# A change to a kernel

A Trainium2 kernel in raw Bass. Each change is traced through the code before it is run; then its result is given, and at the end why.

## The inputs

From the reference program:

~~~python
kernel_name = 'mk_seq_postln_d2_jaxref_r8_7caa44'
~~~

The reference program's inputs, by name, type and shape:

~~~text
L0_attn_x: float32 [4, 512, 128]
L0_attn_W_qkv: float32 [128, 384]
L0_attn_b_qkv: float32 [384]
L0_attn_W_out: float32 [128, 128]
L0_attn_b_out: float32 [128]
L0_ffn_w_gate: float32 [16, 128]
L0_ffn_w1_e: float32 [16, 64, 128]
L0_ffn_w3_e: float32 [16, 64, 128]
L0_ffn_w2_e: float32 [16, 128, 64]
L0_ffn_w1_s: float32 [128, 128]
L0_ffn_w3_s: float32 [128, 128]
L0_ffn_w2_s: float32 [128, 128]
L1_attn_Wq: float32 [128, 128]
L1_attn_bq: float32 [128]
L1_attn_Wk: float32 [128, 128]
L1_attn_bk: float32 [128]
L1_attn_Wv: float32 [128, 128]
L1_attn_bv: float32 [128]
L1_attn_Wo: float32 [128, 128]
L1_attn_bo: float32 [128]
L1_attn_random_matrix: float32 [8, 32]
L1_ffn_W: float32 [128, 128]
L1_ffn_b: float32 [128]
L1_ffn_R: float32 [8, 128]
L1_ffn_A: float32 [8, 16, 128]
L1_ffn_B: float32 [8, 128, 16]
~~~

## The kernel

This version passes the check below. Parts that the changes do not touch are left out, as marked.

~~~python
from collections import defaultdict
from contextlib import ExitStack
import numpy as np
import concourse.bass as bass
from concourse import mybir
P = 128
F32 = mybir.dt.float32
BF16 = mybir.dt.bfloat16
ALU = mybir.AluOpType
ACT = mybir.ActivationFunctionType
X = mybir.AxisListType.X
NB, T, D = 4, 512, 128
NT = T // P
H, DH = 16, 8
HG = 4
NG = H // HG
GROUPS = NB * NG
UNITS = GROUPS * HG * NT
LOOK = 24
KROW = 9 * DH
SROW = KROW + 3
E0, F0, EP = 16, 64, 8
PAIRS = EP + 1
E1, R1 = 8, 16
M1 = 32
HV = DH + 1
KVC = HG * HV
LN_EPS = 1e-5
TWO_ONES = float(np.array([0x3F803F80], np.uint32).view(np.float32)[0])
EARLY = dict(w_kq=4 * D, b_rope=4, cos=T, sin=T, w_v=D, ident=P, bv_row=D)
LATE = dict(w_out=D, bout_row=D, wg=E0, w1s=D, w3s=D, w2s=D, reset16=NT * E0, reset8=NT * E1, w1=E0 * F0, w3=E0 * F0,
            w2=EP * D, wq=D, wk=D, bqk=2, rbd=H * M1 // 2, wv1=D, bv1_row=D, mask=KVC, wo1=D, bo1_row=D,
            lr=E1, la=E1 * R1, lw=D, lb=D, lb_row=D)
LATE_PARTS = (("w_out", "reset8"), ("w1", "w1"), ("w3", "w3"), ("w2", "w2"), ("wq", "lb_row"))
def columns(widths):
    at, out = 0, {}
    for name, n in widths.items():
        out[name] = (at, at + n)
        at += n
    return out, at
EARLY_AT, EARLY_N = columns(EARLY)
LATE_AT, LATE_N = columns(LATE)
TEMPLATE = ((5, "heads", 0), (6, "heads", 1), (7, "heads", 2), (8, "heads", 3), (10, "attnT", 0), (12, "proj", 0),
            (15, "norm0", 0), (18, "resT", 0), (19, "gate", 0), (27, "combine", 0),
            (52, "chunk", 0), (54, "norm1", 0), (58, "x2T", 0), (59, "kT", 0), (60, "qT", 0), (61, "V", 0),
            (62, "K", 0), (63, "Kv", 0), (64, "K", 1), (65, "Kv", 1), (66, "Q", 0), (67, "Qv", 0), (67, "KV", 0),
            (68, "Q", 1), (69, "Qv", 1), (71, "O", 0), (72, "O", 1), (75, "AT", 0), (77, "Y1", 0), (80, "norm2", 0),
            (83, "x3T", 0), (92, "lg", 0), (104, "ghT", 0), (106, "Y2", 0), (109, "norm3", 0), (110, "save", 0))
def walk_of_work():
    at = defaultdict(list)
    for b in range(NB):
        own, base = HG * NT * NG * b, HG * NT * NG * (b + 1)
        if b == 1:
            for off, kind, i in ((-22, "rope", 0), (-21, "rope", 1), (-20, "rope", 2), (-19, "rope", 3), (-10, "split", 0),
                                 (-4, "split", 1), (-3, "store", 0), (3, "store", 1), (8, "val", 0)):
                at[off].append((kind, b, i))
        if b >= 2:
            for off, kind, i in ((11, "rope", 0), (12, "rope", 1), (13, "rope", 2), (14, "rope", 3), (15, "val", 0),
                                 (16, "split", 0), (19, "split", 1), (20, "store", 0), (24, "store", 1)):
                at[own - 64 + off].append((kind, b, i))
        if b:
            for g in range(NG):
                at[own - 64 + 27 + 16 * g].append(("stacks", b, g))
        at[own + 20].append(("bout", b, 0))
        for off, kind, i in TEMPLATE:
            at[base + off].append((kind, b, i))
        for k in range(PAIRS):
            g = base + (23 + 3 * k if k else 20)
            at[g].append(("G", b, k))
            at[g + 1].append(("U", b, k))
            if k:
                at[g + 2].append(("D", b, k - 1))
                at[g + 2].append(("C", b, k))
        at[base + 51].append(("D", b, EP))
    for i, t in enumerate((1, 3, 8, 11, 13)):
        at[t].append(("late", 0, i))
    order = []
    for t in range(-LOOK, max(at) + 1):
        if 0 <= t < UNITS:
            order.append(("S", t, 0))
        u = t + LOOK
        if u < UNITS:
            order.append(("M", u, 0))
            if u % 16 == 15:
                order.append(("mx", u // 16, 0))
        if u % 16 == 2 and 16 <= u < UNITS + 16:
            order.append(("max", u // 16 - 1, 0))
        if t % 4 == 2 and 6 <= t <= UNITS + 2:
            order.append(("PV", t // 4 - 1, 0))
        if t % 16 == 3 and 16 < t < UNITS + 16:
            order.append(("OU", t // 16 - 1, 0))
        order += sorted(at[t], key=lambda s: s[0] not in ("G", "U", "C", "D"))
        order.append(("step", t, 0))
    return order
def program(nc, x_in, xT_in, early_in, late_in, sel_in, identb_in, stack_dram, out):
    with ExitStack() as ctx:
        def sb(name, shape, dt=F32):
            return ctx.enter_context(nc.sbuf_tensor(name, shape, dt))
        def sem(name):
            return ctx.enter_context(nc.semaphore(name))
# ... lines 101 to 107 left out
        xT = sb("xT", [P, NB * T])
        res = sb("res", [P, NB * NT, D])
# ... lines 110 to 112 left out
        QS = sb("QS", [P, H, T], BF16)
        KS = sb("KS", [P, H, T], BF16)
        VA = sb("VA", [P, 2, NT, H, HV])
        probs = sb("probs", [P, 2, HG, T])
        OU = sb("OU", [P, NG, T])
# ... lines 118 to 123 left out
        attnT = sb("attnT", [P, 2, T])
        stats = sb("stats", [P, NT, 6])
        mv = sb("mv", [P, NB, NT, 2])
        var = sb("var", [P, NB, NT])
        rstd = sb("rstd", [P, NB, NT])
        minus_half = sb("minus_half", [P, NT])
        warm = sb("warm", [P, 1])
        rt = sb("rt", [P, 20, NT * E0])
        cT = sb("cT", [3 * E0, NB, T], BF16)
        cparts = sb("cparts", [P, NT, 3 * E0], BF16)
        gate_s = sb("gate_s", [P, 2, T])
        hid = sb("hid", [P, 3, T])
        kT = sb("kT", [P, T])
        qT = sb("qT", [P, T])
        eneg = sb("eneg", [P, 2, T])
        KF = sb("KF", [P, NT, H * M1])
        QF = sb("QF", [P, NG, T])
        VK = sb("VK", [P, NT, H, HV])
        KVB = sb("KVB", [P, NG, KVC])
# ... lines 143 to 146 left out
        ghT = sb("ghT", [P, T])
        psum = ctx.enter_context(nc.psum_tensor("psum", [P, 8, 512], F32))
        ps = [psum[:, i, :] for i in range(8)]
        PVB, YB = 4, 5
        rope_ld, table_ld, early_ld, x_ld, res_ld, identb_ld, sel_ld, init_pool, init_dve = (
            sem(n) for n in ("rope_ld", "table_ld", "early_ld", "x_ld", "res_ld", "identb_ld", "sel_ld", "init_pool",
                             "init_dve"))
# ... lines 154 to 165 left out
        resT_done, x2T_done, x3T_done, kT_done, qT_done = (
            sem(n) for n in ("resT_done", "x2T_done", "x3T_done", "kT_done", "qT_done"))
        sum_done = [sem(f"sum_done{k}") for k in range(4)]
        stat_done = [sem(f"stat_done{k}") for k in range(4)]
        res_done = [sem(f"res_done{k}") for k in range(4)]
        bias_done = [sem(f"bias_done{k}") for k in range(4)]
        expneg_done, cparts_done, cT_done = (sem(n) for n in ("expneg_done", "cparts_done", "cT_done"))
        tanh_done, gated_done, prod_done, hid_done, down_done = (
            sem(n) for n in ("tanh_done", "gated_done", "prod_done", "hid_done", "down_done"))
        dve_chain, pool_chain, act_chain = (sem(n) for n in ("dve_chain", "pool_chain", "act_chain"))
        exp1_done, feat_done, vk_done, kvb_done = (sem(n) for n in ("exp1_done", "feat_done", "vk_done", "kvb_done"))
        lh_done, lsub_done, lexp_done, gh_done, ghT_done, stored = (
            sem(n) for n in ("lh_done", "lsub_done", "lexp_done", "gh_done", "ghT_done", "stored"))
        order = walk_of_work()
        prologue = [("rope", 0, m) for m in range(4)] + [("val", 0, 0)]
        ONE_BANK = ("rope", "val", "max", "heads", "attnT", "proj", "resT", "gate", "combine", "G", "U", "C", "x2T", "kT",
                    "qT", "V", "KV", "O", "AT", "Y1", "x3T", "ghT", "Y2")
        TWO_BANKS = {"K": ("Ka", "Kb"), "Q": ("Qa", "Qb"), "lg": ("lg", "lh")}
        UNCOUNTED = ("S", "M", "OU", "y")
        uses = [[] for _ in range(8)]
        spare, given = [5, 6, 7], 0
        for kind, b, i in prologue + order:
# ... lines 188 to 220 left out
        def bank_of(u):
            return ps[turn[u][0]]
        def wait_free(eng, u):
            bank, n = turn[u]
            if n:
                eng.wait_ge(*read_out(uses[bank][n - 1]))
        def wait_full(eng, u):
            bank, n = turn[u]
            eng.wait_ge(ps_full[bank], n + 1 - sum(v[0] in UNCOUNTED for v in uses[bank][:n]))
        def fullness(u):
            return ps_full[turn[u][0]]
        ADDED = {"proj": 0, "chunk": 1, "Y1": 2, "Y2": 3}
        sums = [(ADDED[kind], b) for kind, b, i in order if kind in ADDED]
        def z_of(k, b):
            return z[:, sums.index((k, b)) % 3, :, :]
        LATE_NEEDS = {k: i for i, (a, e) in enumerate(LATE_PARTS) for k in LATE if LATE_AT[a][0] <= LATE_AT[k][0] <= LATE_AT[e][0]}
        def wait_late(eng, name):
            eng.wait_ge(late_ld[LATE_NEEDS[name]], 16)
        block = ctx.enter_context(nc.Block())
        @block.sync
        def _(sp):
# ... lines 242 to 247 left out
            def store_group(b, i, g):
                src = parts[32 * g:32 * (g + 1), i, :, :]
                for n in range(3):
                    if i == 0:
                        dst = stack_dram[b, 0, g, 24 * n:24 * (n + 1)].rearrange("(p d) j t -> p (d j) t", p=3)
                    else:
                        dst = stack_dram[b, 1, g].rearrange("(p n d) j t -> p n (d j) t", p=3, n=3)[:, n]
                    sp.dma_start(dst.rearrange("p c t -> c p t"), src).then_inc(stack_st[g], 16)
            def load_group(b, g):
                sp.wait_ge(stack_st[g], 96 * (b + 1))
                if b:
                    sp.wait_ge(s_full, 64 * (b - 1) + 16 * (g + 1))
                else:
                    sp.wait_ge(init_pool, 2)
                for i in range(2):
                    dst = (KS, QS)[i][0:KROW, HG * g:HG * (g + 1), :].rearrange("r h t -> r (h t)")
                    sp.dma_start(dst, stack_dram[b, i, g].rearrange("r j t -> r (j t)")).then_inc(qk_ld[g], 16)
            def load_max(G):
                sp.wait_ge(maxp_done, G + 1)
                if G >= NG:
                    sp.wait_ge(s_full, 16 * (G - NG + 1))
                g = G % NG
                for i in range(3):
                    dst = QS[KROW + i:KROW + i + 1, HG * g:HG * (g + 1), :]
                    sp.dma_start(dst.rearrange("i h (q t) -> i (h q) t", q=NT), maxp[16 * i:16 * (i + 1), G % 2, :])\
                        .then_inc(maxrow_ld[G % 2], 16)
            sp.wait_ge(split_done[0], 3)
            store_group(0, 0, 0)
            sp.wait_ge(split_done[1], 3)
            store_group(0, 1, 0)
            for g in range(NG):
                if g + 1 < NG:
                    store_group(0, 0, g + 1)
                    store_group(0, 1, g + 1)
                load_group(0, g)
            sp.dma_start(xT[:, 2 * T:], xT_in[:, 2 * T:]).then_inc(x_ld, 16)
            sp.dma_start(res[:, :, :], x_in.rearrange("(n p) d -> p n d", p=P)).then_inc(res_ld, 16)
            for kind, b, i in order:
                if kind == "max":
# ... lines 287 to 298 left out
                if kind == "save":
                    sp.wait_ge(res_done[3], b + 1)
                    sp.dma_start(out[b * T:(b + 1) * T, :].rearrange("(n p) d -> p n d", p=P),
                                 res[:, b * NT:(b + 1) * NT, :]).then_inc(stored, 16)
            sp.wait_ge(stored, 16 * NB)
        @block.gpsimd
        def _(pool):
            G_ = nc.gpsimd
            n = [0]
            def link(ins):
                n[0] += 1
                ins.then_inc(pool_chain, 1)
                pool.wait_ge(pool_chain, n[0])
            def tt(o, a, b, op):
                return G_.tensor_tensor(out=o, in0=a, in1=b, op=op)
            def rope_split(b, i):
                v = rot[:, 2 * i, :]
                pool.wait_ge(rot_done, 4 * (b - 1) + 2 * i + 2)
                link(tt(v, v, c_["cos"], ALU.mult))
                link(tt(rot[:, 2 * i + 1, :], rot[:, 2 * i + 1, :], c_["sin"], ALU.mult))
                link(tt(v, v, rot[:, 2 * i + 1, :], ALU.add))
                for g in range(NG):
                    pool.wait_ge(stack_st[g], 96 * b)
                G_.tensor_scalar(parts[:, i, 0, :], v, 1.0, None, ALU.mult).then_inc(split_done[i], 1)
            def rest_split(b, i):
                v = rot[:, 2 * i, :]
                pool.wait_ge(split_done[i], 3 * b + 1)
                link(tt(v, v, parts[:, i, 0, :], ALU.subtract))
                G_.tensor_scalar(parts[:, i, 1, :], v, 1.0, None, ALU.mult).then_inc(split_done[i], 1)
                pool.wait_ge(split_done[i], 3 * b + 2)
                tt(parts[:, i, 2, :], v, parts[:, i, 1, :], ALU.subtract).then_inc(split_done[i], 1)
            def split_max(G):
                o = mpart[:, G % 2, :]
                v = negmax[:, G % 4, :]
                pool.wait_ge(sm_free, 16 * (G + 1))
                if G >= 2:
                    wait_full(pool, ("max", G - 2, 0))
                link(G_.tensor_scalar(o[:, 0:16], v, 1.0, None, ALU.mult))
                link(tt(mrest[:, :], v, o[:, 0:16], ALU.subtract))
                link(G_.tensor_scalar(o[:, 16:32], mrest[:, :], 1.0, None, ALU.mult))
                tt(o[:, 32:48], mrest[:, :], o[:, 16:32], ALU.subtract).then_inc(mpart_done, 1)
            def normalise(k, b):
                pool.wait_ge(stat_done[k], b + 1)
                link(G_.tensor_scalar(var[:, b, :], mv[:, b, :, 1], LN_EPS, None, ALU.add))
                link(tt(rstd[:, b, :], var[:, b, :], minus_half[:, :], ALU.pow))
                for t in range(NT):
                    ins = G_.tensor_scalar(res[:, b * NT + t, :], z_of(k, b)[:, t, :], mv[:, b, t, 0:1],
                                           rstd[:, b, t:t + 1], ALU.subtract, ALU.mult)
                ins.then_inc(res_done[k], 1)
            def add_row(name, k, b):
                v = res[:, b * NT:(b + 1) * NT, :]
                tt(v, v, c_[name].unsqueeze(1).to_broadcast([P, NT, D]), ALU.add).then_inc(bias_done[k], 1)
            G_.memset(minus_half[:, :], -0.5).then_inc(init_pool, 1)
            pool.wait_ge(init_pool, 1)
            G_.memset(KS[64:96, :, :].rearrange("p h t -> p (h t)").bitcast(F32), TWO_ONES).then_inc(init_pool, 1)
            pool.wait_ge(init_pool, 2)
            G_.memset(VA[:, :, :, :, DH:HV], 1.0).then_inc(init_pool, 1)
            G_.memset(VK[:, :, :, DH:HV], 1.0).then_inc(init_pool, 1)
            pool.wait_ge(init_pool, 4)
            pool.wait_ge(table_ld, 16)
            for kind, b, i in order:
                if kind == "mx":
                    split_max(b)
                if kind == "rope" and i % 2 == 1:
# ... lines 363 to 367 left out
                    wait_late(pool, "bout_row")
                    add_row("bout_row", 0, b)
                if kind in ("norm0", "norm1", "norm2", "norm3"):
                    normalise(int(kind[4]), b)
                if kind == "x2T":
                    pool.wait_ge(x2T_done, b + 1)
                    wait_late(pool, "bo1_row")
# ... lines 375 to 379 left out
        def _(pe):
            mm = nc.tensor.matmul
            tr = nc.tensor.transpose
            def scores_for_max(u):
                G, i = divmod(u, HG * NT)
                b, g = divmod(G, NG)
                h, qt = HG * g + i // NT, i % NT
                if i == 0:
                    pe.wait_ge(qk_ld[g], 32 * (b + 1))
                if u >= 2:
                    pe.wait_ge(sm_free, u - 1)
                mm(ps[2 + u % 2][:, :], QS[0:KROW, h, qt * P:(qt + 1) * P], KS[0:KROW, h, :],
                   start=True, stop=True).then_inc(sm_full, 1)
            def scores(t):
                n, j = divmod(t, HG)
                G, kt = divmod(n, NT)
                h = HG * (G % NG) + j
                if t % 16 == 0:
                    pe.wait_ge(maxrow_ld[G % 2], 48 * (G // 2 + 1))
                if t >= 2:
                    pe.wait_ge(exp_done, t - 1)
                mm(ps[t % 2][:, :], KS[0:SROW, h, kt * P:(kt + 1) * P], QS[0:SROW, h, :],
                   start=True, stop=True).then_inc(s_full, 1)
# ... lines 403 to 418 left out
            def features(b, i):
                for half, u in enumerate((("Ka", b, i), ("Kb", b, i))):
                    wait_free(pe, u)
                rows = (slice(0, 64), slice(64, 128))
                for t in range(2):
                    for half, u in enumerate((("Ka", b, i), ("Kb", b, i))):
                        k = slice((2 * i + t) * P, (2 * i + t + 1) * P)
                        ins = mm(bank_of(u)[:, t * 256:(t + 1) * 256], kT[rows[half], k], c_["rbd"][rows[half], :],
                                 start=True, stop=True, tile_position=(64 * half, 0))
                        if t == 1:
                            ins.then_inc(fullness(u), 1)
            def query_features(b, i):
                for half, u in enumerate((("Qa", b, i), ("Qb", b, i))):
                    wait_free(pe, u)
                rows = (slice(0, 64), slice(64, 128))
                for half, u in enumerate((("Qa", b, i), ("Qb", b, i))):
                    mm(bank_of(u)[:, :], c_["rbd"][rows[half], i * P:(i + 1) * P], qT[rows[half], :],
                       start=True, stop=True, tile_position=(64 * half, 0)).then_inc(fullness(u), 1)
            def down(b, k):
                pe.wait_ge(hid_done, PAIRS * b + k + 1)
                u = ("y", b, 0)
                if k == 0:
                    wait_free(pe, u)
                w2 = c_["w2"][:, (k - 1) * D:k * D] if k else c_["w2s"]
                for t in range(NT):
                    last_ = mm(bank_of(u)[:, t * D:(t + 1) * D], hid[:, (PAIRS * b + k) % 3, t * P:(t + 1) * P], w2,
                               start=(k == 0 and t == 0), stop=(k == EP and t == NT - 1), skip_group_check=True)
                last_.then_inc(down_done, 1)
            def one_bank(kind, b, i):
# ... lines 448 to 450 left out
                def tile_of(t):
                    return xT[:, b * T + t * P:b * T + (t + 1) * P]
                def cols(t, n_=P):
                    return o[:, t * n_:(t + 1) * n_]
# ... lines 455 to 480 left out
                if kind in ("resT", "x2T", "x3T"):
                    pe.wait_ge(res_done[("resT", "x2T", "x3T").index(kind)], b + 1)
                    for t in range(NT):
                        last_ = tr(cols(t), res[:, b * NT + t, :], ident)
                if kind == "gate":
                    pe.wait_ge(resT_done, b + 1)
                    for t in range(NT):
                        last_ = mm(cols(t, E0), tile_of(t), c_["wg"], start=True, stop=True)
# ... lines 489 to 492 left out
                if kind in ("G", "U"):
                    name = {"G": "w1", "U": "w3"}[kind]
                    wait_late(pe, name)
                    wt = c_[name][:, (i - 1) * 2 * F0:i * 2 * F0] if i else c_[name + "s"]
                    last_ = mm(o[:, :], wt, x, start=True, stop=True)
                if kind == "C":
                    if i == 1:
# ... lines 500 to 543 left out
            def logits(b):
                pe.wait_ge(x3T_done, b + 1)
                for kind, name, n_ in (("lg", "lr", E1), ("lh", "la", P)):
                    u = (kind, b, 0)
                    wait_free(pe, u)
                    for t in range(NT):
                        last_ = mm(bank_of(u)[:, t * n_:(t + 1) * n_], xT[:, b * T + t * P:b * T + (t + 1) * P], c_[name],
                                   start=True, stop=True)
                    last_.then_inc(fullness(u), 1)
# ... lines 553 to 579 left out
        def _(act):
            fn = nc.scalar.activation
            n = [0]
            def exps(t):
                n_, j = divmod(t, HG)
                act.wait_ge(s_full, t + 1)
                if n_ >= 2:
                    act.wait_ge(pv_done, n_ - 1)
                fn(probs[:, n_ % 2, j, :], ps[t % 2][:, :], ACT.Exp, scale=float(DH) ** -0.5).then_inc(exp_done, 1)
            def outputs(G):
                b, g = divmod(G, NG)
                act.wait_ge(pv_done, NT * (G + 1))
                if b and g == 0:
                    wait_full(act, ("heads", b - 1, 3))
                fn(OU[:, g, :], ps[PVB][:, :], ACT.Copy).then_inc(o_evac, 1)
            def exp_below_zero(kind, b, i):
                pair = ((kind + "a", b, i), (kind + "b", b, i))
                first = 8 * b + 4 * (kind == "Q") + 2 * i
                for half, u in enumerate(pair):
                    wait_full(act, u)
                    if first + half >= 2:
                        act.wait_ge(feat_done, first + half - 1)
                    fn(eneg[:, half, :], bank_of(u)[:, :], ACT.Relu, scale=-1.0).then_inc(act_chain, 1)
                    n[0] += 1
                for half, u in enumerate(pair):
                    act.wait_ge(act_chain, n[0] - 1 + half)
                    fn(eneg[:, half, :], eneg[:, half, :], ACT.Exp, scale=-1.0).then_inc(exp1_done, 1)
            act.wait_ge(init_pool, 1)
            fn(warm[:, :], minus_half[:, 0:1], ACT.Exp)
            for kind, b, i in order:
                u = (kind, b, i)
                if kind == "S":
                    exps(b)
                if kind == "OU":
                    outputs(b)
                if kind == "rope":
                    wait_full(act, u)
                    if b >= 2:
                        act.wait_ge(split_done[i // 2], 3 * b)
                    fn(rot[:, i, :], bank_of(u)[:, :], ACT.Identity, bias=c_["b_rope"][:, i:i + 1]).then_inc(rot_done, 1)
                if kind == "max":
                    wait_full(act, u)
                    if b >= 2:
                        act.wait_ge(maxrow_ld[b % 2], 48 * (b // 2))
                    fn(maxp[:, b % 2, :], bank_of(u)[0:48, 0:P], ACT.Copy).then_inc(maxp_done, 1)
                if kind == "attnT":
                    wait_full(act, u)
                    if b:
                        wait_full(act, ("proj", b - 1, 0))
                    fn(attnT[:, 0, :], bank_of(u)[:, :], ACT.Copy).then_inc(attnT_done, 1)
                if kind == "AT":
                    wait_full(act, u)
                    if b:
                        wait_full(act, ("Y1", b - 1, 0))
                    fn(attnT[:, 1, :], bank_of(u)[:, :], ACT.Copy).then_inc(attnT1_done, 1)
                if kind in ("resT", "x2T", "x3T"):
                    wait_full(act, u)
                    if kind == "x2T":
                        act.wait_ge(down_done, (b + 1) * PAIRS)
                    fn(xT[:, b * T:(b + 1) * T], bank_of(u)[:, :], ACT.Copy)\
                        .then_inc({"resT": resT_done, "x2T": x2T_done, "x3T": x3T_done}[kind], 1)
                if kind == "gate":
                    wait_full(act, u)
                    if b:
                        act.wait_ge(cparts_done, b)
                    fn(rt[:, 0, :], bank_of(u)[:, 0:NT * E0], ACT.Exp, scale=-1.0).then_inc(expneg_done, 1)
                if kind == "combine":
                    wait_full(act, u)
                    fn(cT[:, b, :], bank_of(u)[0:3 * E0, :], ACT.Copy).then_inc(cT_done, 1)
                if kind == "G":
                    at = PAIRS * b + i
                    wait_full(act, u)
                    if at >= 2:
                        act.wait_ge(hid_done, at - 1)
                    fn(gate_s[:, at % 2, :], bank_of(u)[:, :], ACT.Tanh, scale=0.5).then_inc(tanh_done, 1)
                if kind in ("kT", "qT"):
                    wait_full(act, u)
                    tile, done, col, user = (kT, kT_done, 0, ("Kb", b - 1, 1)) if kind == "kT" else \
                        (qT, qT_done, 1, ("Qb", b - 1, 1))
                    if b:
                        wait_full(act, user)
                    fn(tile[:, :], bank_of(u)[:, :], ACT.Identity, bias=c_["bqk"][:, col:col + 1]).then_inc(done, 1)
                if kind in ("K", "Q"):
                    exp_below_zero(kind, b, i)
                if kind == "lg":
                    act.wait_ge(lsub_done, b + 1)
                    if b:
                        act.wait_ge(gh_done, b)
                    fn(rl[:, 1, :], rl[:, 0, :], ACT.Exp).then_inc(lexp_done, 1)
                    wait_full(act, ("lh", b, 0))
                    if b:
                        wait_full(act, ("ghT", b - 1, 0))
                    fn(gh[:, :, :].rearrange("p n d -> p (n d)"), bank_of(("lh", b, 0))[:, :], ACT.Copy).then_inc(lh_done, 1)
                if kind == "ghT":
                    wait_full(act, u)
                    if b:
                        wait_full(act, ("Y2", b - 1, 0))
                    fn(ghT[:, :], bank_of(u)[:, :], ACT.Copy).then_inc(ghT_done, 1)
        @block.vector
        def _(dve):
            V = nc.vector
            n = [0]
            def link(ins):
                n[0] += 1
                ins.then_inc(dve_chain, 1)
                dve.wait_ge(dve_chain, n[0])
            def after(ins):
                n[0] += 1
                at = n[0]
                ins.then_inc(dve_chain, 1)
                yield
                dve.wait_ge(dve_chain, at)
            urgent, routing = [], []
            def step(count):
                for _ in range(count):
                    while urgent or routing:
                        chain = urgent or routing
                        if next(chain[0], "end") != "end":
                            break
                        chain.pop(0)
            def finish(everything=False):
                while urgent or everything and routing:
                    step(1)
            def tt(o, a, b, op):
                return V.tensor_tensor(out=o, in0=a, in1=b, op=op)
            def r3(k, e, tile=rt):
                return tile[:, k, 0:NT * e].rearrange("p (t e) -> p t e", e=e)
            def add_residual(k, b, y):
                dve.wait_ge(*((res_done[0] if k == 1 else bias_done[k]), b + 1))
                at = sums.index((k, b))
                if at >= 3:
                    k_, b_ = sums[at - 3]
                    dve.wait_ge(res_done[k_], b_ + 1)
                tt(z_of(k, b), y.rearrange("p (t d) -> p t d", d=D), res[:, b * NT:(b + 1) * NT, :], ALU.add)\
                    .then_inc(sum_done[k], 1)
            stats_used = []
            def statistics(k, b):
                dve.wait_ge(sum_done[k], b + 1)
                if stats_used:
                    dve.wait_ge(*stats_used[-1])
                stats_used.append((stat_done[k], b + 1))
                if k:
                    dve.wait_ge(res_done[k - 1], b + 1)
                for t in range(NT):
                    ins = V.bn_stats(stats[:, t, :], z_of(k, b)[:, t, :])
                    if t < NT - 1:
                        yield
                yield from after(ins)
                for t in range(NT):
                    ins = V.bn_aggr(mv[:, b, t, :], stats[:, t, :])
                ins.then_inc(stat_done[k], 1)
                yield
            def top(tile, vals, m8, k, e, at, reset):
                thr = m8[:, :, k - 1:k].to_broadcast([P, NT, e])
                gt, eq, inc, le = (r3(at + i, e, tile) for i in range(4))
                cnt = tile[:, at + 4, 0:NT]
                tt(eq, vals, thr, ALU.is_equal)
                yield from after(tt(gt, vals, thr, ALU.is_gt))
                V.tensor_tensor_scan(tile[:, at + 2, 0:NT * e], c_[reset], tile[:, at + 1, 0:NT * e], 0.0, ALU.mult, ALU.add)
                yield from after(V.reduce_sum(cnt, gt, X))
                yield from after(V.tensor_scalar(cnt, cnt, -1.0, float(k), ALU.mult, ALU.add))
                yield from after(tt(le, inc, cnt.unsqueeze(2).to_broadcast([P, NT, e]), ALU.is_le))
                yield from after(tt(eq, eq, le, ALU.mult))
                yield from after(tt(gt, gt, eq, ALU.add))
            def route(a):
                dve.wait_ge(expneg_done, a + 1)
                s = r3(1, E0)
                yield from after(V.tensor_scalar(rt[:, 0, :], rt[:, 0, :], 1.0, None, ALU.add))
                yield from after(V.reciprocal(rt[:, 1, :], rt[:, 0, :]))
                sg = rt[:, 1, :].rearrange("p (g e) -> p g e", e=4)
                pr = rt[:, 2:4, :].rearrange("p a n -> p (a n)")[:, 0:96].rearrange("p (g e) -> p g e", e=6)
                tt(pr[:, :, 0:3], sg[:, :, 0:3], sg[:, :, 1:4], ALU.add)
                tt(pr[:, :, 3:5], sg[:, :, 0:2], sg[:, :, 2:4], ALU.add)
                gs = r3(4, 8)
                V.memset(gs[:, :, 4:8], -1.0)
                yield from after(tt(pr[:, :, 5:6], sg[:, :, 0:1], sg[:, :, 3:4], ALU.add))
                yield from after(V.tensor_reduce(out=gs[:, :, 0:4], in_=pr.rearrange("p (t g) e -> p t g e", g=4), axis=X,
                                                 op=ALU.max))
                m8 = r3(5, 8)
                for t in range(NT):
                    ins = V.max(m8[:, t, :], gs[:, t, :])
                yield from after(ins)
                yield from top(rt, gs, m8, 2, 8, 6, "reset8")
                allow = r3(6, 8)[:, :, 0:4]
                am1 = r3(11, 4)
                V.tensor_scalar(am1, allow, -1.0, None, ALU.add)
                mk = rt[:, 12, :].rearrange("p (t g e) -> p t g e", g=4, e=4)
                s44 = rt[:, 1, :].rearrange("p (t g e) -> p t g e", g=4, e=4)
                yield from after(tt(mk, s44, allow.unsqueeze(3).to_broadcast([P, NT, 4, 4]), ALU.mult))
                yield from after(tt(mk, mk, am1.unsqueeze(3).to_broadcast([P, NT, 4, 4]), ALU.add))
                masked = r3(12, E0)
                for t in range(NT):
                    ins = V.max(m8[:, t, :], masked[:, t, :])
                yield from after(ins)
                yield from top(rt, masked, m8, 4, E0, 13, "reset16")
                w = r3(18, E0)
                yield from after(tt(w, s, r3(13, E0), ALU.mult))
                tot = rt[:, 19, 0:NT]
                yield from after(V.reduce_sum(tot, w, X))
                yield from after(V.tensor_scalar(tot, tot, 1e-6, None, ALU.add))
                yield from after(V.reciprocal(tot, tot))
                yield from after(tt(w, w, tot.unsqueeze(2).to_broadcast([P, NT, E0]), ALU.mult))
                if a:
                    wait_full(dve, ("combine", a - 1, 0))
                yield from after(V.tensor_copy(cparts[:, :, 0:E0], w))
                yield from after(tt(w, w, cparts[:, :, 0:E0], ALU.subtract))
                yield from after(V.tensor_copy(cparts[:, :, E0:2 * E0], w))
                tt(cparts[:, :, 2 * E0:], w, cparts[:, :, E0:2 * E0], ALU.subtract).then_inc(cparts_done, 1)
                yield
# ... lines 789 to 809 left out
            def reduce_scores(u):
                G, i = divmod(u, HG * NT)
                dve.wait_ge(sm_full, u + 1)
                if i == 0 and G >= 4:
                    dve.wait_ge(mpart_done, G - 3)
                V.tensor_reduce(out=negmax[:, G % 4, i:i + 1], in_=ps[2 + u % 2][:, :], axis=X, op=ALU.max,
                                negate=True).then_inc(sm_free, 1)
            def first_rope(u):
                m = u[2]
                wait_full(dve, u)
                if m == 0:
                    dve.wait_ge(table_ld, 16)
                V.scalar_tensor_tensor(out=rot[:, m, :], in0=bank_of(u)[:, :], scalar=c_["b_rope"][:, m:m + 1],
                                       in1=c_["cos"] if m % 2 == 0 else c_["sin"],
                                       op0=ALU.add, op1=ALU.mult).then_inc(rot0_done, 1)
                if m % 2:
                    dve.wait_ge(rot0_done, m + 1)
                    i = m // 2
                    v = rot[:, m - 1, :]
                    link(tt(v, v, rot[:, m, :], ALU.add))
                    V.tensor_copy(parts[:, i, 0, :], v).then_inc(split_done[i], 1)
                    dve.wait_ge(split_done[i], 1)
                    link(tt(v, v, parts[:, i, 0, :], ALU.subtract))
                    V.tensor_copy(parts[:, i, 1, :], v).then_inc(split_done[i], 1)
                    dve.wait_ge(split_done[i], 2)
                    tt(parts[:, i, 2, :], v, parts[:, i, 1, :], ALU.subtract).then_inc(split_done[i], 1)
            def new_values(b):
                u = ("val", b, 0)
                wait_full(dve, u)
                if b >= 2:
                    dve.wait_ge(pv_done, NG * NT * (b - 1))
                tt(VA[:, b % 2, :, :, 0:DH], bank_of(u)[:, :].rearrange("p (t h d) -> p t h d", t=NT, d=DH),
                   c_["bv_row"].rearrange("p (h d) -> p h d", d=DH).unsqueeze(1).to_broadcast([P, NT, H, DH]),
                   ALU.add).then_inc(v_done, 1)
            def gated(b, k):
                at = PAIRS * b + k
                h_ = gate_s[:, at % 2, :]
                dve.wait_ge(tanh_done, at + 1)
                V.scalar_tensor_tensor(out=h_, in0=h_, scalar=1.0, in1=bank_of(("G", b, k))[:, :],
                                       op0=ALU.add, op1=ALU.mult).then_inc(gated_done, 1)
                step(1)
                wait_full(dve, ("U", b, k))
                dve.wait_ge(gated_done, at + 1)
                if k:
                    tt(h_, h_, bank_of(("U", b, k))[:, :], ALU.mult).then_inc(prod_done, 1)
                else:
                    if at >= 3:
                        dve.wait_ge(down_done, at - 2)
                    V.scalar_tensor_tensor(out=hid[:, at % 3, :], in0=h_, scalar=0.5, in1=bank_of(("U", b, k))[:, :],
                                           op0=ALU.mult, op1=ALU.mult).then_inc(hid_done, 1)
            def weighed(b, k):
                at = PAIRS * b + k
                dve.wait_ge(prod_done, EP * b + k)
                wait_full(dve, ("C", b, k))
                if at >= 3:
                    dve.wait_ge(down_done, at - 2)
                tt(hid[:, at % 3, :], gate_s[:, at % 2, :], bank_of(("C", b, k))[:, :], ALU.mult).then_inc(hid_done, 1)
            def above_zero(kind, b, i):
                first = 8 * b + 4 * (kind == "Q") + 2 * i
                for half in range(2):
                    u = (kind + "ab"[half], b, i)
                    dve.wait_ge(exp1_done, first + half + 1)
                    if b and i == 0 and half == 0:
                        wait_full(dve, ("KV", b - 1, 0) if kind == "K" else ("O", b - 1, 1))
                    if kind == "K":
                        o = KF[:, 2 * i:2 * i + 2, half * 256:(half + 1) * 256]
                        e, v = (a.rearrange("p (t f) -> p t f", t=2) for a in (eneg[:, half, :], bank_of(u)))
                    else:
                        o, e, v = QF[:, 2 * half + i, :], eneg[:, half, :], bank_of(u)[:, :]
                    V.scalar_tensor_tensor(out=o, in0=v, scalar=0.0, in1=e, op0=ALU.max, op1=ALU.add)\
                        .then_inc(feat_done, 1)
                    step(1)
            V.memset(ps[PVB][:, :], 0.0).then_inc(init_dve, 1)
            for s in prologue:
                if s[0] == "rope":
                    first_rope(s)
                else:
                    dve.wait_ge(early_ld, 16)
                    new_values(0)
            for kind, b, i in order:
                u = (kind, b, i)
                if kind == "M":
                    reduce_scores(b)
                if kind == "step":
                    step(6 if routing else 3)
                if kind == "val":
                    new_values(b)
                if kind == "heads":
                    wait_full(dve, u)
                    if b and i == 0:
                        wait_full(dve, ("attnT", b - 1, 0))
                    v = bank_of(u)[:, :].rearrange("p (h c) -> p h c", c=32)
                    link(V.reciprocal(rden[:, i, :], v[:, :, DH]))
                    tt(attn[:, 0, i, :].rearrange("p (h d) -> p h d", d=DH), v[:, :, 0:DH],
                       rden[:, i, :].unsqueeze(2).to_broadcast([P, H, DH]), ALU.mult).then_inc(attn_done, 1)
                if kind in ("proj", "Y1", "Y2"):
                    wait_full(dve, u)
# ... lines 907 to 909 left out
                    dve.wait_ge(down_done, (b + 1) * PAIRS)
                    add_residual(1, b, ps[YB][:, :])
                    urgent.append(statistics(1, b))
                if kind in ("norm0", "norm1", "norm2", "norm3", "combine", "ghT"):
                    finish(kind in ("combine", "ghT"))
                if kind == "gate":
                    wait_late(dve, "reset16")
                    routing.append(route(b))
# ... lines 918 to 921 left out
                if kind == "V":
                    wait_full(dve, u)
                    if b:
                        wait_full(dve, ("KV", b - 1, 0))
                    wait_late(dve, "bv1_row")
                    tt(VK[:, :, :, 0:DH], bank_of(u)[:, :].rearrange("p (t h d) -> p t h d", t=NT, d=DH),
# ... lines 928 to 954 left out
def rows(v):
    return np.broadcast_to(np.asarray(v)[None, :], (P, v.shape[0]))
def kernel(**inputs):
# ... lines 958 to 965 left out
    order, partner = head * DH + d, head * DH + (d + DH // 2) % DH
# ... lines 967 to 983 left out
    def reset(e):
        v = np.ones((P, NT, e), np.float32)
        v[:, :, 0] = 0.0
        return v.reshape(P, NT * e)
# ... lines 988 to 1007 left out
    args = [nc.dram_tensor(k, v.shape, mybir.dt.from_np(v.dtype), kind="ExternalInput").ap() for k, v in arrays.items()]
    stack_dram = nc.dram_tensor("stack_dram", (NB, 2, NG, KROW, HG, T), BF16, kind="Internal").ap()
    out = nc.dram_tensor("out_y", (NB * T, D), F32, kind="ExternalOutput").ap()
# ... lines 1011 to 1014 left out
~~~

## The check

Each version is built for the chip and then run in the instruction-level simulator with its race detector on. The run must end, and the outputs must be finite and agree with the reference within bounds. A version can fail by a data race, a semaphore race, a deadlock, NaN or inf, wrong values, a read of memory that it has not written, or a refusal by the build. The simulator fills memory that was never written with NaN and refuses most reads of bytes that still belong to an earlier tile.

## Change 1, to the kernel above

~~~diff
--- before.py
+++ after.py
@@ -40,38 +40,37 @@
     return out, at
 EARLY_AT, EARLY_N = columns(EARLY)
 LATE_AT, LATE_N = columns(LATE)
-TEMPLATE = ((5, "heads", 0), (6, "heads", 1), (7, "heads", 2), (8, "heads", 3), (10, "attnT", 0), (12, "proj", 0),
-            (15, "norm0", 0), (18, "resT", 0), (19, "gate", 0), (27, "combine", 0),
-            (52, "chunk", 0), (54, "norm1", 0), (58, "x2T", 0), (59, "kT", 0), (60, "qT", 0), (61, "V", 0),
-            (62, "K", 0), (63, "Kv", 0), (64, "K", 1), (65, "Kv", 1), (66, "Q", 0), (67, "Qv", 0), (67, "KV", 0),
-            (68, "Q", 1), (69, "Qv", 1), (71, "O", 0), (72, "O", 1), (75, "AT", 0), (77, "Y1", 0), (80, "norm2", 0),
-            (83, "x3T", 0), (92, "lg", 0), (104, "ghT", 0), (106, "Y2", 0), (109, "norm3", 0), (110, "save", 0))
+GATES = 5
+TEMPLATE = ((5, "heads", 0), (7, "heads", 1), (10, "heads", 2), (11, "heads", 3), (13, "attnT", 0), (14, "proj", 0),
+            (17, "norm0", 0), (20, "resT", 0), (21, "gate", 0), (33, "combine", 0),
+            (58, "chunk", 0), (60, "norm1", 0), (62, "x2T", 0), (63, "kT", 0), (64, "qT", 0), (65, "V", 0),
+            (66, "K", 0), (67, "Kv", 0), (68, "K", 1), (69, "Kv", 1), (70, "Q", 0), (71, "Qv", 0), (72, "KV", 0),
+            (73, "Q", 1), (74, "Qv", 1), (76, "O", 0), (78, "O", 1), (80, "AT", 0), (82, "Y1", 0), (85, "norm2", 0),
+            (88, "x3T", 0), (94, "lg", 0), (110, "ghT", 0), (112, "Y2", 0), (115, "norm3", 0), (118, "save", 0))
 def walk_of_work():
     at = defaultdict(list)
     for b in range(NB):
         own, base = HG * NT * NG * b, HG * NT * NG * (b + 1)
+        if b >= 2:
+            for off, kind, i in ((25, "rope", 0), (26, "rope", 1), (27, "rope", 2), (28, "rope", 3), (34, "split", 0),
+                                 (38, "store", 0), (41, "split", 1), (46, "store", 1)):
+                at[own - 128 + off].append((kind, b, i))
+            at[own - 64 + 9].append(("val", b, 0))
         if b == 1:
-            for off, kind, i in ((-22, "rope", 0), (-21, "rope", 1), (-20, "rope", 2), (-19, "rope", 3), (-10, "split", 0),
-                                 (-4, "split", 1), (-3, "store", 0), (3, "store", 1), (8, "val", 0)):
+            for off, kind, i in ((-18, "split", 0), (-14, "split", 1), (-13, "store", 0), (-3, "store", 1), (8, "val", 0)):
                 at[off].append((kind, b, i))
-        if b >= 2:
-            for off, kind, i in ((11, "rope", 0), (12, "rope", 1), (13, "rope", 2), (14, "rope", 3), (15, "val", 0),
-                                 (16, "split", 0), (19, "split", 1), (20, "store", 0), (24, "store", 1)):
-                at[own - 64 + off].append((kind, b, i))
         if b:
             for g in range(NG):
-                at[own - 64 + 27 + 16 * g].append(("stacks", b, g))
+                at[own - 64 + 17 + 16 * g].append(("stacks", b, g))
         at[own + 20].append(("bout", b, 0))
         for off, kind, i in TEMPLATE:
             at[base + off].append((kind, b, i))
         for k in range(PAIRS):
-            g = base + (23 + 3 * k if k else 20)
-            at[g].append(("G", b, k))
-            at[g + 1].append(("U", b, k))
+            at[base + 21 + 3 * k].append(("G", b, k))
+            at[base + 22 + 3 * k].append(("U", b, k))
             if k:
-                at[g + 2].append(("D", b, k - 1))
-                at[g + 2].append(("C", b, k))
-        at[base + 51].append(("D", b, EP))
+                at[base + 32 + 3 * k].append(("C", b, k))
+            at[base + (33 + 3 * k if k else 24)].append(("D", b, k))
     for i, t in enumerate((1, 3, 8, 11, 13)):
         at[t].append(("late", 0, i))
     order = []
@@ -131,7 +130,7 @@
         rt = sb("rt", [P, 20, NT * E0])
         cT = sb("cT", [3 * E0, NB, T], BF16)
         cparts = sb("cparts", [P, NT, 3 * E0], BF16)
-        gate_s = sb("gate_s", [P, 2, T])
+        gate_s = sb("gate_s", [P, GATES, T])
         hid = sb("hid", [P, 3, T])
         kT = sb("kT", [P, T])
         qT = sb("qT", [P, T])
@@ -167,6 +166,7 @@
             sem(n) for n in ("resT_done", "x2T_done", "x3T_done", "kT_done", "qT_done"))
         sum_done = [sem(f"sum_done{k}") for k in range(4)]
         stat_done = [sem(f"stat_done{k}") for k in range(4)]
+        rstd_done = [sem(f"rstd_done{k}") for k in range(4)]
         res_done = [sem(f"res_done{k}") for k in range(4)]
         bias_done = [sem(f"bias_done{k}") for k in range(4)]
         expneg_done, cparts_done, cT_done = (sem(n) for n in ("expneg_done", "cparts_done", "cT_done"))
@@ -177,7 +177,7 @@
         lh_done, lsub_done, lexp_done, gh_done, ghT_done, stored = (
             sem(n) for n in ("lh_done", "lsub_done", "lexp_done", "gh_done", "ghT_done", "stored"))
         order = walk_of_work()
-        prologue = [("rope", 0, m) for m in range(4)] + [("val", 0, 0)]
+        prologue = [("rope", 0, m) for m in range(4)] + [("val", 0, 0)] + [("rope", 1, m) for m in range(4)]
         ONE_BANK = ("rope", "val", "max", "heads", "attnT", "proj", "resT", "gate", "combine", "G", "U", "C", "x2T", "kT",
                     "qT", "V", "KV", "O", "AT", "Y1", "x3T", "ghT", "Y2")
         TWO_BANKS = {"K": ("Ka", "Kb"), "Q": ("Qa", "Qb"), "lg": ("lg", "lh")}
@@ -275,10 +275,10 @@
             store_group(0, 0, 0)
             sp.wait_ge(split_done[1], 3)
             store_group(0, 1, 0)
-            for g in range(NG):
-                if g + 1 < NG:
-                    store_group(0, 0, g + 1)
-                    store_group(0, 1, g + 1)
+            load_group(0, 0)
+            for g in range(1, NG):
+                store_group(0, 0, g)
+                store_group(0, 1, g)
                 load_group(0, g)
             sp.dma_start(xT[:, 2 * T:], xT_in[:, 2 * T:]).then_inc(x_ld, 16)
             sp.dma_start(res[:, :, :], x_in.rearrange("(n p) d -> p n d", p=P)).then_inc(res_ld, 16)
@@ -337,14 +337,10 @@
                 link(tt(mrest[:, :], v, o[:, 0:16], ALU.subtract))
                 link(G_.tensor_scalar(o[:, 16:32], mrest[:, :], 1.0, None, ALU.mult))
                 tt(o[:, 32:48], mrest[:, :], o[:, 16:32], ALU.subtract).then_inc(mpart_done, 1)
-            def normalise(k, b):
+            def deviation(k, b):
                 pool.wait_ge(stat_done[k], b + 1)
                 link(G_.tensor_scalar(var[:, b, :], mv[:, b, :, 1], LN_EPS, None, ALU.add))
-                link(tt(rstd[:, b, :], var[:, b, :], minus_half[:, :], ALU.pow))
-                for t in range(NT):
-                    ins = G_.tensor_scalar(res[:, b * NT + t, :], z_of(k, b)[:, t, :], mv[:, b, t, 0:1],
-                                           rstd[:, b, t:t + 1], ALU.subtract, ALU.mult)
-                ins.then_inc(res_done[k], 1)
+                tt(rstd[:, b, :], var[:, b, :], minus_half[:, :], ALU.pow).then_inc(rstd_done[k], 1)
             def add_row(name, k, b):
                 v = res[:, b * NT:(b + 1) * NT, :]
                 tt(v, v, c_[name].unsqueeze(1).to_broadcast([P, NT, D]), ALU.add).then_inc(bias_done[k], 1)
@@ -356,7 +352,7 @@
             G_.memset(VK[:, :, :, DH:HV], 1.0).then_inc(init_pool, 1)
             pool.wait_ge(init_pool, 4)
             pool.wait_ge(table_ld, 16)
-            for kind, b, i in order:
+            for kind, b, i in prologue[5:] + order:
                 if kind == "mx":
                     split_max(b)
                 if kind == "rope" and i % 2 == 1:
@@ -368,7 +364,7 @@
                     wait_late(pool, "bout_row")
                     add_row("bout_row", 0, b)
                 if kind in ("norm0", "norm1", "norm2", "norm3"):
-                    normalise(int(kind[4]), b)
+                    deviation(int(kind[4]), b)
                 if kind == "x2T":
                     pool.wait_ge(x2T_done, b + 1)
                     wait_late(pool, "bo1_row")
@@ -606,7 +602,7 @@
                     fn(eneg[:, half, :], eneg[:, half, :], ACT.Exp, scale=-1.0).then_inc(exp1_done, 1)
             act.wait_ge(init_pool, 1)
             fn(warm[:, :], minus_half[:, 0:1], ACT.Exp)
-            for kind, b, i in order:
+            for kind, b, i in prologue[5:] + order:
                 u = (kind, b, i)
                 if kind == "S":
                     exps(b)
@@ -649,9 +645,9 @@
                 if kind == "G":
                     at = PAIRS * b + i
                     wait_full(act, u)
-                    if at >= 2:
-                        act.wait_ge(hid_done, at - 1)
-                    fn(gate_s[:, at % 2, :], bank_of(u)[:, :], ACT.Tanh, scale=0.5).then_inc(tanh_done, 1)
+                    if at >= GATES:
+                        act.wait_ge(hid_done, at - GATES + 1)
+                    fn(gate_s[:, at % GATES, :], bank_of(u)[:, :], ACT.Tanh, scale=0.5).then_inc(tanh_done, 1)
                 if kind in ("kT", "qT"):
                     wait_full(act, u)
                     tile, done, col, user = (kT, kT_done, 0, ("Kb", b - 1, 1)) if kind == "kT" else \
@@ -690,16 +686,20 @@
                 yield
                 dve.wait_ge(dve_chain, at)
             urgent, routing = [], []
-            def step(count):
+            def step(count, chains=None):
                 for _ in range(count):
-                    while urgent or routing:
-                        chain = urgent or routing
+                    while chains if chains is not None else urgent or routing:
+                        chain = chains if chains is not None else urgent or routing
                         if next(chain[0], "end") != "end":
                             break
                         chain.pop(0)
             def finish(everything=False):
                 while urgent or everything and routing:
                     step(1)
+            def spread(t):
+                step(2, urgent)
+                if routing:
+                    step(3, routing)
             def tt(o, a, b, op):
                 return V.tensor_tensor(out=o, in0=a, in1=b, op=op)
             def r3(k, e, tile=rt):
@@ -729,6 +729,14 @@
                     ins = V.bn_aggr(mv[:, b, t, :], stats[:, t, :])
                 ins.then_inc(stat_done[k], 1)
                 yield
+            def normalise(k, b):
+                dve.wait_ge(rstd_done[k], b + 1)
+                for t in range(NT):
+                    ins = V.tensor_scalar(res[:, b * NT + t, :], z_of(k, b)[:, t, :], mv[:, b, t, 0:1],
+                                          rstd[:, b, t:t + 1], ALU.subtract, ALU.mult)
+                    if t == NT - 1:
+                        ins.then_inc(res_done[k], 1)
+                    yield
             def top(tile, vals, m8, k, e, at, reset):
                 thr = m8[:, :, k - 1:k].to_broadcast([P, NT, e])
                 gt, eq, inc, le = (r3(at + i, e, tile) for i in range(4))
@@ -843,11 +851,11 @@
                    ALU.add).then_inc(v_done, 1)
             def gated(b, k):
                 at = PAIRS * b + k
-                h_ = gate_s[:, at % 2, :]
+                h_ = gate_s[:, at % GATES, :]
                 dve.wait_ge(tanh_done, at + 1)
                 V.scalar_tensor_tensor(out=h_, in0=h_, scalar=1.0, in1=bank_of(("G", b, k))[:, :],
                                        op0=ALU.add, op1=ALU.mult).then_inc(gated_done, 1)
-                step(1)
+                step(1, urgent)
                 wait_full(dve, ("U", b, k))
                 dve.wait_ge(gated_done, at + 1)
                 if k:
@@ -863,7 +871,7 @@
                 wait_full(dve, ("C", b, k))
                 if at >= 3:
                     dve.wait_ge(down_done, at - 2)
-                tt(hid[:, at % 3, :], gate_s[:, at % 2, :], bank_of(("C", b, k))[:, :], ALU.mult).then_inc(hid_done, 1)
+                tt(hid[:, at % 3, :], gate_s[:, at % GATES, :], bank_of(("C", b, k))[:, :], ALU.mult).then_inc(hid_done, 1)
             def above_zero(kind, b, i):
                 first = 8 * b + 4 * (kind == "Q") + 2 * i
                 for half in range(2):
@@ -878,20 +886,18 @@
                         o, e, v = QF[:, 2 * half + i, :], eneg[:, half, :], bank_of(u)[:, :]
                     V.scalar_tensor_tensor(out=o, in0=v, scalar=0.0, in1=e, op0=ALU.max, op1=ALU.add)\
                         .then_inc(feat_done, 1)
-                    step(1)
+                    step(1, urgent)
             V.memset(ps[PVB][:, :], 0.0).then_inc(init_dve, 1)
-            for s in prologue:
-                if s[0] == "rope":
-                    first_rope(s)
-                else:
-                    dve.wait_ge(early_ld, 16)
-                    new_values(0)
+            for s in prologue[:4]:
+                first_rope(s)
+            dve.wait_ge(early_ld, 16)
+            new_values(0)
             for kind, b, i in order:
                 u = (kind, b, i)
                 if kind == "M":
                     reduce_scores(b)
                 if kind == "step":
-                    step(6 if routing else 3)
+                    spread(b)
                 if kind == "val":
                     new_values(b)
                 if kind == "heads":
@@ -910,8 +916,13 @@
                     dve.wait_ge(down_done, (b + 1) * PAIRS)
                     add_residual(1, b, ps[YB][:, :])
                     urgent.append(statistics(1, b))
-                if kind in ("norm0", "norm1", "norm2", "norm3", "combine", "ghT"):
-                    finish(kind in ("combine", "ghT"))
+                if kind in ("norm0", "norm1", "norm2", "norm3", "resT", "x2T", "x3T", "save"):
+                    finish()
+                if kind[:4] == "norm":
+                    urgent.append(normalise(int(kind[4]), b))
+                if kind in ("combine", "ghT"):
+                    while routing:
+                        step(1, routing)
                 if kind == "gate":
                     wait_late(dve, "reset16")
                     routing.append(route(b))
~~~

### Trace

1. The diff, hunk by hunk.
- TEMPLATE and walk_of_work: new offsets. G/U move to base+21+3k and base+22+3k, C to base+32+3k, D to base+24 and base+33+3k. Batch 1 ropes leave the walk, later ropes/splits/stores move to own-128, stacks to +17.
- gate_s: 2 to GATES=5 slots.
- rstd_done[4]: new semaphores.
- prologue: gains four ("rope",1,m).
- sync: load_group(0,0) goes ahead of the group 1 stores.
- gpsimd: normalise becomes deviation (var, rstd); its loop starts at prologue[5:].
- scalar: loop starts at prologue[5:]; G indexes gate_s by at % 5 and waits hid_done >= at-4.
- vector: step takes a chain list, spread is new, normalise writes res, gated/weighed index by 5, the prologue is split, finish points change.

2. Does the five-slot gate_s lose data? Tanh `at` waits `hid_done, at - GATES + 1`, so hid indices up to at-5 are finished. Hid order is k=0 at U0 (base+22), then C1..C8 at base+35..base+56, monotone over batches (next U0 is base+86). In the walk, G_k at base+21+3k needs C_{k-5} at base+17+3k, which is earlier. Growth is three 2 KiB slots per partition. Closed.

3. Is the hid ring of 3 safe? weighed waits `down_done, at - 2`, so D_{k-3} has run. D_{k-3} stands at base+24+3k for k>3, ahead of C_k at base+32+3k. D8 at base+57 precedes chunk at base+58. Closed by that wait.

4. Normalisation on DVE. bn_aggr gives stat_done, Pool's pow gives rstd_done, and DVE waits `rstd_done[k], b + 1` before reading mv, rstd and z. The last tensor_scalar gives res_done. The fp32 [P,1] scalars are legal there: the Trainium skill on VectorE scalar operands allows two of one dtype. statistics(k) waits res_done[k-1] before rewriting mv, which also orders the next var/rstd writes. Pool's add_row at x2T waits x2T_done, which follows PE's wait on res_done[1].

5. DVE now waits on its own res_done. Could such a wait precede its increment? add_residual order: proj0 (+14), chunk0 (+58), proj1 (+78), Y1_0 (+82), Y2_0 (+112), chunk1 (+122), proj2 (+142), Y1_1 (+146). Y1_0 needs proj0, flushed at resT (+20). Y2_0 needs chunk0, flushed at x2T (+62). proj2 needs Y1_0, flushed at x3T (+88). Y1_1 needs Y2_0, flushed at save (+118). The last save, t=374, lies inside the range and calls finish(). No self-wait is unmet.

6. Batch 1 ropes in the prologue. Pool's rope_split(1,i) waits stack_st[g] >= 96 for every g; SP issues those stores without waiting on Pool beyond init_pool 2. SP's load_group(0,0) needs stack_st[0] >= 96 from stores already issued. For b=2, ropes at t=25..28 need split_done 6 (splits at -18, -14) and stack_st 192 (stores at -13, -3). val 2 at t=73 needs pv_done 16, whose last PV is at t=66. stacks(1,g) at 17+16g needs S up to 16g+15. No loop here. The PE prologue and bank assignment are left out.

7. PSUM banks and the new interleaving. Fixed users: S on `ps[t % 2]` (0, 1), M on `ps[2 + u % 2]` (2, 3), PVB=4, and YB=5 for y from D0 to chunk. Everything else draws on `spare`, which starts as `[5, 6, 7]`. So while y is open, M is running and S is running, only banks 6 and 7 remain.

8. Is any item inserted between a G and its U? G's bank is read by tanh on ACT and by the first op of gated on DVE (`in1=bank_of(("G", b, k))`). gated then waits for U, so G and U form a pair. Walk modulo 64, with y open from +24 to +58:
- +24 G1, x3T; +25 U1: two banks, and U1 reuses G1's after gated_done.
- +27 G2, rope2; +28 U2: the same.
- +33 G4, combine; +34 U4: the same.
- +42 max, G7; +43 U7: no insertion.
- +30 G3, then lg; +31 U3: lg takes two banks (`"lg": ("lg", "lh")`).

9. Real numbers for the last: base for b=0 is 64, so lg 0 is at t=158. Base for b=1 is 128, so G(1,3) is at 128+21+9 = 158 and U(1,3) at 159. The sort puts G first. D(1,0) is at t=152 and chunk 1 at 186, so y holds bank 5. M at t=159 is u=183, under 256, so banks 2 and 3 are busy. Live together: G(1,3), lg, lh, with only banks 6 and 7.

10. Follow PE at t=158. G3 fills one bank and lg the other. For lh, logits calls `wait_free(pe, u)`: the bank is either G3's, freed by the DVE read in gated, or lg's, freed by a DVE read of the logits. By rotation it is G3's. PE stops there; S159, M(183) and U3 sit behind it in its queue.

11. Can DVE free G3's bank? If gated is called at U, DVE first meets M at t=159: `dve.wait_ge(sm_full, u + 1)` asks for 184, and the matmul of u=183 is behind lh on PE. DVE never reaches gated, and PE never gets the bank. If gated is called at G instead, its first op frees G3, but it then waits for U3. U3 needs a bank, by rotation lg's, which DVE reads only after gated. Both readings close a cycle.

12. Could lsub be issued early enough to help? Step 30 gives routing three advances. route has 29 yields and takes 27 of them over steps 21..29, so a logits chain in that list gets about one advance. Even a fully issued lsub frees only lg's bank, while rotation puts lh on G3's.

13. Did the old walk avoid this? Old lg was at +92, that is +28 of the next batch. Old G/U pairs were 26/27 and 29/30, so lg fell between pairs. The old layout met no such case; the new one puts lg inside a pair.

14. Other two-bank places. Q1 at +9 takes two, with val behind it, and max follows at +10. DVE's M at +10 is issued on PE before max, and Qv1's own wait is only exp1_done. K0/Kv at +2/+3 and Q0/Qv at +6/+7 are clean.

15. Weighing. Slot counts, normalisation and DMA order hold on the printed lines. The lg/lh pair between G(1,3) and U(1,3) needs four banks, y included, where three exist, and in-order PE and DVE queues then wait on each other. The allocator is partly left out, which leaves some doubt. The forecast is a hang near t=158.

Verdict before the run: it deadlocks (chance of passing: 30 in 100).

### Result

The version failed with a data race.

~~~text
RaceCondition: Single-core race (core 0)
WRITE(xT) without proper synchronization with prior op READ(xT) which is PE instruction #335, but this WRITE is only synchronized with PE instructions through #332.
Prior Instruction I-1291 :  PE Matmult wait:S[late_ld1]>=16 out=[dt.float32@psum_set+3072:[[4096, 128], [1, 512]]] in=[dt.float32@xT_set:[[2048, 128], [1, 512]], dt.float32@late_set+272:[[5406, 128], [1, 128]]] start_tensor_calc=True stop_tensor_calc=True tile_size=(128, 128) tile_position=(0, 0)  update:S[ps_full6]++1
Current Instruction I-3685 : ACT Activation wait:S[ps_full7]>=12 out=[dt.float32@xT_set:[[2048, 128], [1, 512]]] in=[dt.float32@psum_set+3584:[[4096, 128], [1, 512]], 0, 1, 0] func=ActivationFunctionType.Copy  update:S[resT_done]++1
~~~

## Trying a fix

The write is ACT's copy with `update:S[resT_done]`, into columns 0 to 511 of `xT`, so batch 0. The read is the PE matmul on `late_set+272`, the offset of `w1s`: `G` of batch 0, pair 0. The change puts `gate` and that `G` both at base+21, and the sort key in `walk_of_work` places `G` first. The printed `resT_done` wait stands in `gate`, one matmul too late. A repair needs that wait before `G`; moving `gate` to base+20 restores the old order and covers every batch. Step 9 also finds `lg` inside a G/U pair. It moves to base+93, and its routing chain is drained there. Batch 3's `val` shares t=137 with `Q` 1; it moves past `Qv`, as likely only two banks rotate.

~~~diff
--- before.py
+++ after.py
@@ -42,10 +42,11 @@
 LATE_AT, LATE_N = columns(LATE)
 GATES = 5
+LOGITS = 93
 TEMPLATE = ((5, "heads", 0), (7, "heads", 1), (10, "heads", 2), (11, "heads", 3), (13, "attnT", 0), (14, "proj", 0),
-            (17, "norm0", 0), (20, "resT", 0), (21, "gate", 0), (33, "combine", 0),
+            (17, "norm0", 0), (20, "resT", 0), (20, "gate", 0), (33, "combine", 0),
             (58, "chunk", 0), (60, "norm1", 0), (62, "x2T", 0), (63, "kT", 0), (64, "qT", 0), (65, "V", 0),
             (66, "K", 0), (67, "Kv", 0), (68, "K", 1), (69, "Kv", 1), (70, "Q", 0), (71, "Qv", 0), (72, "KV", 0),
             (73, "Q", 1), (74, "Qv", 1), (76, "O", 0), (78, "O", 1), (80, "AT", 0), (82, "Y1", 0), (85, "norm2", 0),
-            (88, "x3T", 0), (94, "lg", 0), (110, "ghT", 0), (112, "Y2", 0), (115, "norm3", 0), (118, "save", 0))
+            (88, "x3T", 0), (LOGITS, "lg", 0), (110, "ghT", 0), (112, "Y2", 0), (115, "norm3", 0), (118, "save", 0))
 def walk_of_work():
     at = defaultdict(list)
@@ -56,5 +57,5 @@
                                  (38, "store", 0), (41, "split", 1), (46, "store", 1)):
                 at[own - 128 + off].append((kind, b, i))
-            at[own - 64 + 9].append(("val", b, 0))
+            at[own - 64 + 12].append(("val", b, 0))
         if b == 1:
             for off, kind, i in ((-18, "split", 0), (-14, "split", 1), (-13, "store", 0), (-3, "store", 1), (8, "val", 0)):
@@ -701,4 +702,7 @@
                 if routing:
                     step(3, routing)
+                if (t - LOGITS) % (HG * NT * NG) == 0:
+                    while routing:
+                        step(1, routing)
             def tt(o, a, b, op):
                 return V.tensor_tensor(out=o, in0=a, in1=b, op=op)
~~~

PE now meets the `resT_done` wait of `gate` before the first `G` of each batch, so the reported race closes. At base+93 `lg` stands after `U` 2 and before `G` 3 of the next batch. The risk is a third fault later in the walk, since the run stopped in batch 0, and the allocator and the logits chain are left out. No space is added. Passing is somewhat likelier than not. Chance of passing: 60 in 100.

The patched version passed the check.

The pass confirms that `gate` at base+20, with its `resT_done` wait, closes the race; the patched version was not run on a chip. This cures the fault and adds no wait on PE. The `LOGITS` drain gives up part of the spreading of the routing steps. The moves of `lg` and `val` and the drain rest on the left-out bank assignment and logits chain, as a guess; no run tested them alone, so none is proven needed. For `val` at t=137 the printed lines do not show that only two banks rotate: `spare` starts with three, and batch 0's y has ended at chunk (t=122) while batch 1's opens at t=152.

## Why change 1 failed

The deciding rule, from the Trainium skill's architecture overview, is that engines run in parallel and synchronize only through semaphores. ACT's copy waits only for the transposes' count, so a read of the same columns that PE issues after those transposes, without having waited for `resT_done` or for anything ordered after the copy, is ordered neither before nor after it. The kernel before the change had gate at 19 and G0 at 20, so gate's wait, met first on in-order PE, protected G0.

On a chip. The harm would be real too: G0 could read the old xT, or a mixture. That is not run on a chip.

The trace in hindsight. Step 8 listed what shares a time with a G but began at "+24 G1, x3T", so +21, where G0 meets gate, was never visited. Step 1 had G0 at base+21, and the diff prints gate at 21. Step 9 even used the sort ("The sort puts G first") without applying it at t=85.

The forecast hang at t=158 was not reached: the reported race is in batch 0, near t=85. Its timing arithmetic holds: lg 0 and G(1,3) both fall at 158, U(1,3) at 159. But step 10's "By rotation it is G3's" assigns banks without the assignment being visible, so the cycle in steps 10 and 11 is only possible. The patched version does not have this interleaving: lg at base+93 gives t=157, between U(1,2) at 156 and G(1,3) at 158. Its pass therefore does not show whether the hang was real, nor whether `val` at +9 would have failed.

To carry over. When a schedule table changes the order of items, apply any tie-breaking sort, and check that every access once covered by another item's semaphore wait still comes after that wait on its engine or is ordered in some other way.
